# A change to a kernel

A Trainium2 kernel in raw Bass. Each change is traced through the code before it is run; then its result is given, and at the end why.

## The inputs

From the reference program:

~~~python
kernel_name = 'mk_adaln_d1_jaxref_r8_a32c88'
~~~

The reference program's inputs, by name, type and shape:

~~~text
L0_attn_hidden_states: float32 [4, 512, 512]
L0_attn_Wq: float32 [4096, 512]
L0_attn_Wkr: float32 [512, 512]
L0_attn_Wdk: float32 [512, 512]
L0_attn_Wupk: float32 [512, 512]
L0_attn_Wupv: float32 [1024, 512]
L0_attn_Wo: float32 [512, 4096]
L0_ffn_router_weight: float32 [64, 512]
L0_ffn_router_bias: float32 [64]
L0_ffn_expert_bias: float32 [64, 512]
L0_c: float32 [4, 512]
L0_wmod: float32 [512, 3072]
~~~

## The kernel

This version passes the check below. Parts that the changes do not touch are left out, as marked.

~~~python
from contextlib import ExitStack
import numpy as np
import concourse.bass as bass
from concourse import mybir
F32 = mybir.dt.float32
F32R = mybir.dt.float32r
ALU = mybir.AluOpType
ACT = mybir.ActivationFunctionType
P = 128
BATCH, SEQ, HID = 4, 512, 512
HEADS, KV, HD = 32, 8, 128
GROUP = HEADS // KV
LOW = 64
ROPE_HALF = 32
EXPERTS = 64
CH = HID // P
QT = SEQ // P
TILES = BATCH * QT
STEPS = BATCH * GROUP
NOPE = HD - 2 * ROPE_HALF
KVC = NOPE + HD
CAUSAL = P * QT * (QT + 1) // 2
SCALE = 1.0 / float(np.sqrt(np.float32(HD)))
EPS = 1e-5
MASKED = -1e30
LOWEST = -3e38
CHUNKS = ["wo0", "wo1", "wo2", "wo3", "wk", "wq0", "wv", "wq1", "wq2", "wq3"]
CHUNK_STEP = {1: [0, 1], 2: [2], 3: [3], 10: [4, 5], 11: [6], 12: [7], 13: [8], 14: [9]}
HALVES = [(3, 2), (1, 0)]
FIRST_CHUNKS = CHUNKS[4:]
def q_offset(qt):
    return P * qt * (qt + 1) // 2
KEY_ORDER = [0, 1, 3, 2]
KEY_OFFSET = {0: 0, 1: 512, 3: 896, 2: 1024}
class Mark:
    def __init__(self, ctx, nc, name, per=1, stride=STEPS, start=0):
        self.sem, self.per, self.stride, self.start = ctx.enter_context(nc.semaphore(name)), per, stride, start
    def up(self, instruction):
        instruction.then_inc(self.sem, 1)
    def wait(self, engine, t, n=None):
        g, k = t
        n = self.per if n is None else n
        constant = self.start + self.per * k + n
        if isinstance(g, int):
            value = self.per * self.stride * g + constant
            if value > 0:
                engine.wait_ge(self.sem, value)
        else:
            assert constant > 0
            engine.wait_ge(self.sem, g * (self.per * self.stride) + constant)
class Count:
    def __init__(self, ctx, nc, name):
        self.sem, self.value = ctx.enter_context(nc.semaphore(name)), 0
    def up(self, instruction, by=1):
        instruction.then_inc(self.sem, by)
        self.value += by
        return self.value
    def wait(self, engine, value=None):
        engine.wait_ge(self.sem, self.value if value is None else value)
def build(nc, A, out):
    pe, act, dve, pool, sp = nc.tensor, nc.scalar, nc.vector, nc.gpsimd, nc.sync
    ctx = ExitStack()
    with ctx:
        def mark(name, per=1, stride=STEPS, start=0):
            return Mark(ctx, nc, name, per, stride, start)
        def count(name):
            return Count(ctx, nc, name)
        F_RING, W_RING = 5, 4
        base = (nc.sbuf_base + 63) // 64 * 64
        class Region:
            def __init__(self, start):
                self.at = start
            def take(self, name, shape, dt=F32):
                t = nc.alloc_sbuf_tensor_at(name, shape, dt, offset=self.at)
                self.at += (4 * int(np.prod(shape[1:])) + 31) // 32 * 32
                return t
# ... lines 77 to 80 left out
        mask = whole.take("mask", [P, SEQ])
        y = whole.take("y", [P, TILES, HID])
        modT = whole.take("modT", [P, 2, CH, BATCH])
        stage = [whole.take(f"stage{i}", [P, HID]) for i in range(2)]
# ... lines 85 to 93 left out
        OT = [whole.take(f"OT_{p}", [P, GROUP, SEQ], F32R) for p in ("hi", "lo")]
        PT = [whole.take(f"PT_{p}", [P, CAUSAL], F32R) for p in ("hi", "lo")]
# ... lines 96 to 123 left out
        after2 = Region(lo_start + 2 * hT_bytes)
        h2 = [(after1 if i < F_RING - 1 else after2).take(f"h2_{i}", [P, HID]) for i in range(F_RING)]
        gate1, shift2, scale2, gate2 = [], [], [], []
        for b in range(BATCH):
            under = Region(hi_start + b * hT_bytes)
            for tiles, n in ((gate1, "gate1"), (shift2, "shift2"), (scale2, "scale2"), (gate2, "gate2")):
                tiles.append(under.take(f"{n}_{b}", [P, HID]))
        x_in, h2T = stage[0], stage[1]
        under_OT = Region(shared)
# ... lines 133 to 144 left out
        stats = under_probs1.take("stats", [P, QT, 6])
        mean_var = under_probs1.take("mean_var", [P, TILES, 2])
        ve = under_probs1.take("ve", [P, TILES])
        rstd = under_probs1.take("rstd", [P, TILES])
        power = under_probs1.take("power", [P, TILES])
        assert under_probs1.at <= probs_at[2]
        under_qT1 = Region(qT1_at)
# ... lines 152 to 157 left out
        bank = {n: ctx.enter_context(nc.psum_tensor(f"bank_{n}", [P, 512], F32))
                for n in ("ta", "tb", "s3", "s2", "s1", "q", "pv", "x")}
        wc_d = nc.dram_tensor("wc_scratch", [KV, P, CH, KVC], F32).ap()
        mod_d = nc.dram_tensor("mod_scratch", [4, BATCH, HID], F32).ap()
        d_ident = count("d_ident")
        d_const, d_c, d_wdk = count("d_const"), count("d_c"), count("d_wdk")
        d_x = [count(f"d_x{b}") for b in range(BATCH)]
        d_wmod = [count(f"d_wmod{j}") for j in range(6)]
        d_wup = [count(f"d_wup{i}") for i in range(2)]
        d_wc = [count(f"d_wc{i}") for i in range(4)]
        d_mod = [count(f"d_mod{i}") for i in range(2)]
        pe_mod, pe_comb, pe_xt, pe_modT = count("pe_mod"), count("pe_comb"), count("pe_xt"), count("pe_modT")
        act_pro, act_comb, act_h = count("act_pro"), count("act_comb"), count("act_h")
        dve_pro, dve_mod, dve_ln, dve_xn, dve_h = (count("dve_pro"), count("dve_mod"), count("dve_ln"),
                                                   count("dve_xn"), count("dve_h"))
        pool_ln, pool_h = count("pool_ln"), count("pool_h")
        x_tiles = A["x"].rearrange("(b j p) n -> b p j n", p=P, j=QT)
        wmod_v = A["wmod"].rearrange("(c p) (j n) -> j p c n", p=P, n=HID)
        def load_wmod(j):
            d_wmod[j].up(sp.dma_start(wmod[j][:], wmod_v[j]), 16)
        def load_wup(n):
            if n >= 2:
                pe_comb.wait(sp, CH * (n - 1))
            d_wup[n % 2].up(sp.dma_start(wup[n % 2][:], A["wup"][n]), 16)
        def load_x(b):
            d_x[b].up(sp.dma_start(y[:, QT * b:QT * b + QT, :], x_tiles[b]), 16)
        d_c.up(act.dma_start(c_in[:], A["c"]), 16)
        d_wdk.up(sp.dma_start(wdk[:], A["wdk"].rearrange("(c p) n -> p c n", p=P)), 16)
        load_wup(0)
        load_x(0)
# ... lines 188 to 194 left out
        act_pro.wait(dve)
        n = dve_pro.up(dve.tensor_scalar(c_exp[:], c_exp[:], 1.0, None, ALU.add))
        dve_pro.wait(dve, n)
        n = dve_pro.up(dve.reciprocal(c_exp[:], c_exp[:]))
        dve_pro.wait(dve, n)
        silu_ready = dve_pro.up(dve.tensor_tensor(c_silu[:], c_in[:], c_exp[:], ALU.mult))
        dve_pro.up(dve.memset(power[:], -0.5))
        power_ready = dve_pro.value
        def modulation(j):
            ps = bank["ta" if j % 2 == 0 else "tb"]
            dve_pro.wait(pe, silu_ready)
            d_wmod[j].wait(pe, 16)
# ... lines 207 to 219 left out
            elif j in (1, 4):
                mod_read.append(dve_mod.up(dve.tensor_scalar(where, ps[0:BATCH, :], 1.0, None, ALU.add)))
            else:
                if j == 5:
                    dve_mod.wait(dve, gate_read[0])
                dve_mod.up(dve.tensor_scalar(gate_a[:], ps[0:BATCH, :], 0.0, 2.0, ALU.is_ge, ALU.mult))
                dve_mod.wait(dve)
                mod_read.append(dve_mod.up(dve.scalar_tensor_tensor(
                    out=gate_b[:], in0=gate_a[:], scalar=-1.0, in1=ps[0:BATCH, :], op0=ALU.add, op1=ALU.mult)))
                dve_mod.wait(dve)
                dve_mod.up(dve.tensor_scalar(gate_b[:], gate_b[:], 0.25, None, ALU.max))
                dve_mod.wait(dve)
                gate_read.append(dve_mod.up(dve.scalar_tensor_tensor(
                    out=where, in0=gate_a[:], scalar=-1.0, in1=gate_b[:], op0=ALU.add, op1=ALU.mult)))
            mod_done.append(dve_mod.value)
        def store_modulation(j):
            act.wait_ge(dve_mod.sem, mod_done[j])
            d_mod[j % 2].up(act.dma_start(mod_d[j - 2], modrow[:, j % 2, :]), 16)
        mod_read, mod_done, gate_read = [], [], []
        def transpose_modulation():
            dve_mod.wait(pe)
            d_ident.wait(pe)
            for j in range(2):
                for c in range(CH):
                    o = (j * CH + c) * BATCH
                    mm = pe.transpose(bank["q"][:, o:o + BATCH], modrow[:, j, c * P:(c + 1) * P],
                                      ident[0:BATCH, 0:BATCH])
            pe_modT.up(mm)
            pe_modT.wait(dve)
            modT_ready.append(dve_pro.up(dve.tensor_copy(modT[:].rearrange("p j c b -> p (j c b)"),
                                                         bank["q"][:, 0:2 * CH * BATCH])))
        modT_ready = []
        def layer_norm(b):
# ... lines 253 to 262 left out
            s = slice(QT * b, QT * b + QT)
            n = pool_ln.up(pool.tensor_scalar(ve[:, s], mean_var[:, s, 1], EPS, None, ALU.add))
            pool_ln.wait(pool, n)
            n = pool_ln.up(pool.tensor_tensor(rstd[:, s], ve[:, s], power[:, s], ALU.pow))
            pool_ln.wait(dve, n)
            for j in range(QT):
                i = QT * b + j
                m = dve.tensor_scalar(y[:, i, :], y[:, i, :], mean_var[:, i, 0:1], rstd[:, i:i + 1],
                                      ALU.subtract, ALU.mult)
            dve_xn.up(m)
        def transpose_h(n):
            b, c = n // CH, n % CH
            ps = bank["s1" if n % 2 == 0 else "pv"]
            dve_xn.wait(pe, b + 1)
            if n >= 2:
# ... lines 278 to 286 left out
            dve_h.up(dve.tensor_scalar(h_raw[n % 2][:], ps[:], modT[:, 1, c, b:b + 1], modT[:, 0, c, b:b + 1],
                                       ALU.mult, ALU.add))
            dve_h.wait(act, n + 1)
            if c == 0 and b >= 2:
# ... lines 291 to 320 left out
        COMBINED = KV // 2 * CH
        COMBINE_BANKS = ["s3", "s2"] * (COMBINED // 2 - 1) + ["ta", "tb"]
        act_w = mark("act_w", 1, len(CHUNKS))
        pool_w = mark("pool_w", 1, len(CHUNKS))
        d_w = [ctx.enter_context(nc.semaphore(f"d_w{i}")) for i in range(2)]
        parts = [2 if c == "wk" else 1 for c in CHUNKS]
        FIRST = len(FIRST_CHUNKS)
        def chunk_event(i):
            return FIRST + i
        def dma_value(g, i):
            per = sum(parts[j] for j in range(i % 2, len(CHUNKS), 2))
            before = sum(parts[4 + j] for j in range(i % 2, FIRST, 2))
            local = sum(parts[j] for j in range(i % 2, i + 1, 2))
            return g * (16 * per) + 16 * (before + local)
        def first_dma_value(i):
            return 16 * sum(parts[4 + j] for j in range(i % 2, i + 1, 2))
        def chunk_load(g, name, slot, free):
            free()
            to = stage[slot]
            if name.startswith("wo"):
                src = A["wo"][bass.ts(g * GROUP + int(name[2]), P), :]
                sp.dma_start(to[:], src).then_inc(d_w[slot], 16)
            elif name.startswith("wq"):
                src = A["wq"][bass.ts(g * GROUP + int(name[2]), P), :]
                sp.dma_start(to[:], src).then_inc(d_w[slot], 16)
            elif name == "wv":
                src = wc_rows[bass.ts(g, P), :].rearrange("p (c k) -> p c k", c=CH)[:, :, NOPE:KVC]
                sp.dma_start(to[:].rearrange("p (c k) -> p c k", c=CH), src).then_inc(d_w[slot], 16)
            else:
                cols = to[:].rearrange("p (a k) -> p a k", k=2 * ROPE_HALF)
                rope = A["wkr"][bass.ts(g, P), :].rearrange("p (a k) -> p a k", k=ROPE_HALF)
                sp.dma_start(cols[:, :, 0:ROPE_HALF], rope).then_inc(d_w[slot], 16)
                nope = wc_rows[bass.ts(g, P), :].rearrange("p (c k) -> p c k", c=CH)[:, :, 0:NOPE]
                for_c = to[:].rearrange("p (c a k) -> p c a k", c=CH, a=2)[:, :, :, ROPE_HALF:2 * ROPE_HALF]
                sp.dma_start(for_c, nope.rearrange("p c (a k) -> p c a k", a=2)).then_inc(d_w[slot], 16)
        wc_rows = wc_d.rearrange("g p c k -> (g p) (c k)")
        def chunk_target(name):
            n = int(name[2]) if name[-1].isdigit() else 0
            flat = {"wo": lambda w: wo[w][:, n, :],
                    "wq": lambda w: wq[w][:, n].rearrange("p c d -> p (c d)"),
                    "wk": lambda w: wk[w][:].rearrange("p c d -> p (c d)"),
                    "wv": lambda w: wv[w][:].rearrange("p c d -> p (c d)")}[name[:2]]
            return flat(0), flat(1)
        def chunk_split(name, slot, landed, event, free):
            hi, lo = chunk_target(name)
            act.wait_ge(d_w[slot], landed)
            free()
            act_w.up(act.activation(hi, stage[slot][:], ACT.Copy))
            act_w.wait(pool, event)
            pool_w.up(pool.tensor_tensor(lo, stage[slot][:], hi.bitcast(F32), ALU.subtract))
# ... lines 371 to 400 left out
        def passes(hi_lo_a, hi_lo_b):
            return [(hi_lo_a[0], hi_lo_b[1]), (hi_lo_a[1], hi_lo_b[0]), (hi_lo_a[0], hi_lo_b[0])]
        def unit_of(t):
            return t[0], t[1] // GROUP
        def before(t, n=1):
            return t[0], t[1] - n
        def q_proj(t):
# ... lines 408 to 410 left out
            if b == 0:
                i = CHUNKS.index(f"wq{h}")
                shift = 0 if k < STEPS else 1
                pool_w.wait(pe, (g, len(CHUNKS) * (shift - 1) + chunk_event(i)), 1)
            for c in range(CH):
# ... lines 416 to 419 left out
        def q_rope(t):
            pe_qp.wait(dve, t)
            pool_q.wait(dve, before(t))
            dve.tensor_tensor(rot_c[:], bank["q"][:], cos_t[:], ALU.mult)
            dve.tensor_tensor(rot_s[0:64, :], bank["q"][64:128, :], sin_t[64:128, :], ALU.mult)
            dve_r.up(dve.tensor_tensor(rot_s[64:128, :], bank["q"][0:64, :], sin_t[0:64, :], ALU.mult))
            dve_r.wait(pool, t)
            pool_a.up(pool.tensor_tensor(rot_c[:], rot_c[:], rot_s[:], ALU.add))
        def q_split(t):
            hi, lo = qT[t[1] % 2]
            pool_a.wait(act, t)
            pe_s.wait(act, before(t, 2))
            act_q.up(act.activation(hi[:], rot_c[:], ACT.Copy))
            act_q.wait(pool, t)
            pool_q.up(pool.tensor_tensor(lo[:], rot_c[:], hi[:].bitcast(F32), ALU.subtract))
        def project(u, weights, chunk):
            g, b = u
            if b % BATCH == 0:
                shift = 0 if b < BATCH else 1
                pool_w.wait(pe, (g, len(CHUNKS) * (shift - 1) + chunk_event(CHUNKS.index(chunk))), 1)
            for c in range(CH):
                for n, (w, x) in enumerate(passes(weights, hT)):
                    mm = pe.matmul(bank["x"][:], w[:, c, :], x[:, (b % BATCH) * CH + c, :],
                                   start=(c == 0 and n == 0), stop=(c == CH - 1 and n == 2))
            return mm
        def k_proj(u):
            dve_y.wait(pe, before(u, 2))
            pe_k.up(project(u, wk, "wk"))
        def v_proj(u):
            act_kn.wait(pe, u)
            pe_v.up(project(u, wv, "wv"))
        def v_raw(u):
            pe_v.wait(act, u)
            act_k.wait(act, u)
            pool_k.wait(act, u)
            act_vraw.up(act.activation(kv_raw[:], bank["x"][:], ACT.Copy))
        def k_rope(u):
            ps = bank["x"]
            pe_k.wait(dve, u)
            dve.tensor_tensor(kv_raw[:], ps[:], cos_t[:], ALU.mult)
            dve.tensor_tensor(kv_rot[0:32, :], ps[64:96, :], sin_t[64:96, :], ALU.mult)
            dve_kr.up(dve.tensor_tensor(kv_rot[64:96, :], ps[0:32, :], sin_t[0:32, :], ALU.mult))
            dve_kr.wait(pool, u)
            pool_ka.up(pool.tensor_tensor(kv_raw[:], kv_raw[:], kv_rot[:], ALU.add))
        def k_nope(u):
            pool_ka.wait(act, u)
            act.activation(kv_raw[32:64, :], bank["x"][32:64, :], ACT.Copy)
            act_kn.up(act.activation(kv_raw[96:128, :], bank["x"][96:128, :], ACT.Copy))
        def k_split(u):
            act_kn.wait(act, u)
            pe_s.wait(act, (u[0], GROUP * u[1] - 1))
            act_k.up(act.activation(kT[0][:], kv_raw[:], ACT.Copy))
            act_k.wait(pool, u)
            pool_k.up(pool.tensor_tensor(kT[1][:], kv_raw[:], kT[0][:].bitcast(F32), ALU.subtract))
        def v_transpose(u):
            act_vraw.wait(pe, u)
            for j in range(QT):
                mm = pe.transpose(bank["x"][:, j * P:(j + 1) * P], kv_raw[:, j * P:(j + 1) * P], ident[:])
            pe_vt.up(mm)
        v_flat = [w[:].rearrange("p j d -> p (j d)") for w in v]
        def v_split_hi(u):
            pe_vt.wait(act, u)
            pe_pv.wait(act, (u[0], GROUP * u[1] - 1))
            act_v.up(act.activation(v_flat[0], bank["x"][:], ACT.Copy))
        def v_split_lo(u):
            act_v.wait(dve, u)
            dve_v.up(dve.tensor_tensor(v_flat[1], bank["x"][:], v_flat[0].bitcast(F32), ALU.subtract))
        score_bank = {3: bank["s3"][:, 0:512], 2: bank["s2"][:, 0:384], 1: bank["s1"][:, 0:256],
                      0: bank["s1"][:, 256:384]}
        QUERY_ORDER = [3, 2, 1, 0]
        def scores(t, middle=lambda: None):
            pool_q.wait(pe, t)
            if t[1] % GROUP == 0:
                pool_k.wait(pe, unit_of(t))
            dve_s.wait(pe, before(t))
            for qt in QUERY_ORDER:
                for n, (q, k) in enumerate(passes(qT[t[1] % 2], kT)):
                    mm = pe.matmul(score_bank[qt], q[:, qt * P:(qt + 1) * P], k[:, 0:(qt + 1) * P],
                                   start=(n == 0), stop=(n == 2))
                pe_s.up(mm)
                if qt == 2:
                    middle()
        def row(t, qt):
            return probs[t[1] % 2][:, q_offset(qt):q_offset(qt + 1)]
        def mask_and_max(t, half):
            m = t[1] % 2
            for qt in HALVES[half]:
                if qt:
                    pe_s.wait(dve, t, 4 if qt == 1 else 4 - qt)
                    dve.memset(wait_slot[:, qt:qt + 1], 0.0)
                ins = dve.tensor_tensor_reduce(row(t, qt), score_bank[qt], mask[:, SEQ - (qt + 1) * P:], 1.0, LOWEST,
                                               ALU.add, ALU.max, row_max[m][:, qt:qt + 1])
            dve_s.up(ins)
            dve_s.wait(dve, t, half + 1)
            cols = slice(HALVES[half][1], HALVES[half][0] + 1)
            dve_nm.up(dve.tensor_scalar(neg_max[m][:, cols], row_max[m][:, cols], -SCALE, None, ALU.mult))
        def exponentials(t, half):
            m = t[1] % 2
            dve_nm.wait(act, t, half + 1)
            for qt in HALVES[half]:
                ins = act.activation(row(t, qt), row(t, qt), ACT.Exp, bias=neg_max[m][:, qt:qt + 1], scale=SCALE,
                                     accum_out=row_sum[m][:, qt:qt + 1])
            act_exp.up(ins)
        def invert_sums(t, half):
            m = t[1] % 2
            cols = slice(HALVES[half][1], HALVES[half][0] + 1)
            act_exp.wait(dve, t, half + 1)
            dve_ri.up(dve.reciprocal(row_inv[m][:, cols], row_sum[m][:, cols]))
        def normalise(t, half):
            dve_ri.wait(act, t, half + 1)
            for qt in HALVES[half]:
                ins = act.activation(row(t, qt), row(t, qt), ACT.Copy, scale=row_inv[t[1] % 2][:, qt:qt + 1])
            if half:
                act_norm.up(ins)
        T_PARTS = [("ta", [0]), ("tb", [1, 3]), ("ta", [2])]
# ... lines 535 to 547 left out
        def part_range(n):
            keys = T_PARTS[n][1]
            start = KEY_OFFSET[keys[0]]
            return start, sum((QT - kb) * P for kb in keys)
        def split_part(t, n):
            at, size = part_range(n)
            pe_t.wait(act, t, n + 1)
            act_t.up(act.activation(PT[0][:, at:at + size], bank[T_PARTS[n][0]][:, 0:size], ACT.Copy))
            act_t.wait(dve, t, n + 1)
            dve_t.up(dve.tensor_tensor(PT[1][:, at:at + size], bank[T_PARTS[n][0]][:, 0:size],
                                       PT[0][:, at:at + size].bitcast(F32), ALU.subtract))
        def values(t, first_unit=False):
            h = t[1] % GROUP
            dve_t.wait(pe, t)
            if h == 0:
                dve_v.wait(pe, unit_of(t))
                dve_y.wait(pe, before(unit_of(t)), 3)
            else:
                dve_o.wait(pe, before(t))
            for kb in KEY_ORDER:
                for n, (a, p) in enumerate(passes(v, PT)):
                    mm = pe.matmul(bank["pv"][:, kb * P:SEQ], a[:, kb, :],
                                   p[:, KEY_OFFSET[kb]:KEY_OFFSET[kb] + (QT - kb) * P],
                                   start=(kb == 0 and n == 0), stop=(kb == KEY_ORDER[-1] and n == 2))
            pe_pv.up(mm)
        def o_split_hi(t):
            pe_pv.wait(act, t)
            act_o.up(act.activation(OT[0][:, t[1] % GROUP, :], bank["pv"][:], ACT.Copy))
        def o_split_lo(t):
            h = t[1] % GROUP
            act_o.wait(dve, t)
            dve_o.up(dve.tensor_tensor(OT[1][:, h, :], bank["pv"][:], OT[0][:, h, :].bitcast(F32), ALU.subtract))
        def out_proj(u, last=False, tiles=range(QT)):
            dve_o.wait(pe, (u[0], GROUP * u[1] + GROUP - 1))
            if u[1] == 0:
                pool_w.wait(pe, (u[0], chunk_event(3)), 1)
            for j in tiles:
                ps = bank["pv" if j % 2 == 0 else "x"]
                if j == 1 and not last:
                    dve_v.wait(pe, (u[0], u[1] + 1))
                if j >= 2:
                    dve_y.wait(pe, u, j - 1)
                if last:
                    pe.matmul(ps[:], ident[:], y[:, TILES - QT + j, :], start=True, stop=False)
                for h in range(GROUP):
                    for n, (o, w) in enumerate(passes(OT, wo)):
                        mm = pe.matmul(ps[:], o[:, h, j * P:(j + 1) * P], w[:, h, :],
                                       start=(h == 0 and n == 0 and not last), stop=(h == GROUP - 1 and n == 2))
                pe_op.up(mm)
        def add_out(u, tiles=range(QT)):
            for j in tiles:
                ps = bank["pv" if j % 2 == 0 else "x"]
                i = (u[1] % BATCH) * QT + j
                pe_op.wait(dve, u, j + 1)
                dve_y.up(dve.tensor_tensor(y[:, i, :], ps[:], y[:, i, :], ALU.add))
        def gate_out(j):
            ps = bank["pv" if j % 2 == 0 else "x"]
            pe_op.wait(dve, last_unit, j + 1)
            if j == 0:
                d_rows[BATCH - 1].wait(dve, 64)
            dve_y.up(dve.tensor_tensor(y[:, TILES - QT + j, :], ps[:], gate1[BATCH - 1][:], ALU.mult))
        final, last_unit = (KV - 1, STEPS - 1), (KV - 1, BATCH - 1)
        class Tiles:
            def __init__(self, name):
                self.sem = ctx.enter_context(nc.semaphore(name))
            def up(self, instruction):
                instruction.then_inc(self.sem, 1)
            def wait(self, engine, i):
                if i >= 0:
                    engine.wait_ge(self.sem, min(i, TILES - 1) + 1)
        (gated, x1, stat, aggregated, with_eps, root, normed, scaled, shifted, transposed, h2T_copy, logits_done,
         bias, minus_max, exp_done, top_done, replaced, chosen, weighed, wT, wT_copy, mix_done, mixed, gated2,
         out_done) = (Tiles(f"f_{n}") for n in (
             "gated", "x1", "stat", "aggregated", "with_eps", "root", "normed", "scaled", "shifted", "transposed",
             "h2T", "logits", "bias", "minus_max", "exp", "top", "replaced", "chosen", "weighed", "wT", "wT_copy",
             "mix", "mixed", "gated2", "out"))
        d_xin, d_router = count("d_xin"), count("d_router")
        d_rows = [count(f"d_rows{b}") for b in range(BATCH)]
        d_out = [count(f"d_out{i}") for i in range(F_RING)]
        x_rows = A["x"].rearrange("(i p) n -> i p n", p=P)
        out_rows = out.rearrange("(i p) n -> i p n", p=P)
        def real(stage):
            def run(i, *args):
                if 0 <= i < TILES:
                    stage(i, *args)
            return run
        @real
        def ffn_load(i):
            b = i // QT
            if i == 0:
                pool_w.wait(sp, (KV - 1, chunk_event(3)), 1)
                pe_qp.wait(sp, (KV - 1, GROUP - 1))
                d_router.up(sp.dma_start(experts[:], A["eb"]), 16)
                d_router.up(sp.dma_start(router[:], A["rw"]), 16)
                d_router.up(sp.dma_start(router_bias[:], A["rb"].broadcast_to([P, EXPERTS])), 16)
            x1.wait(sp, i - 1)
            d_xin.up(sp.dma_start(x_in[:], x_rows[i]), 16)
            if i % QT == 0:
                load_rows(b + 1)
        def load_rows(b):
            if b < BATCH:
                pe_qp.wait(sp, (KV - 1, GROUP * b + GROUP - 1))
                for n, tiles in enumerate((gate1, shift2, scale2, gate2)):
                    d_rows[b].up(sp.dma_start(tiles[b][:], mod_d[n, b:b + 1, :].broadcast_to([P, HID])), 16)
        @real
        def ffn_gate(i):
            b, j = i // QT, i % QT
            if b == BATCH - 1:
                return
            d_rows[b].wait(pool, 64)
            dve_y.wait(pool, (KV - 1, b), j + 1)
            gated.up(pool.tensor_tensor(y[:, i, :], y[:, i, :], gate1[b][:], ALU.mult))
        @real
        def ffn_x1(i):
            if i < TILES - QT:
                gated.wait(dve, i)
            else:
                dve_y.wait(dve, last_unit, i - (TILES - QT) + 1)
            d_xin.wait(dve, 16 * (i + 1))
            x1.up(dve.tensor_tensor(y[:, i, :], y[:, i, :], x_in[:], ALU.add))
        @real
        def ffn_stats(i):
            m = i % F_RING
            x1.wait(dve, i)
            mixed.wait(dve, i - F_RING)
            stat.up(dve.bn_stats(bn6[m][:], y[:, i, :]))
            stat.wait(dve, i)
            aggregated.up(dve.bn_aggr(small[m][:, 0:2], bn6[m][:]))
            aggregated.wait(pool, i)
            with_eps.up(pool.tensor_scalar(small[m][:, 2:3], small[m][:, 1:2], EPS, None, ALU.add))
            with_eps.wait(pool, i)
            root.up(pool.tensor_tensor(small[m][:, 3:4], small[m][:, 2:3], minus_half[:], ALU.pow))
        @real
        def ffn_norm(i, with_pool=True):
            b, m = i // QT, i % F_RING
            if i % QT == 0:
                d_rows[b].wait(dve, 64)
            if i in (0, F_RING - 1):
                pe_qp.wait(dve, (KV - 1, (2 if i == 0 else 3) * GROUP - 1))
            if i >= F_RING:
                d_out[m].wait(dve, 16 * (i // F_RING))
            mean, rstd_i = small[m][:, 0:1], small[m][:, 3:4]
            if with_pool:
                root.wait(dve, i)
                normed.up(dve.tensor_scalar(h2[m][:], y[:, i, :], mean, rstd_i, ALU.subtract, ALU.mult))
                normed.wait(pool, i)
                scaled.up(pool.tensor_tensor(h2[m][:], h2[m][:], scale2[b][:], ALU.mult))
                scaled.wait(pool, i)
                shifted.up(pool.tensor_tensor(h2[m][:], h2[m][:], shift2[b][:], ALU.add))
            else:
                aggregated.wait(dve, i)
                scaled.up(dve.scalar_tensor_tensor(out=h2[m][:], in0=y[:, i, :], scalar=mean, in1=scale2[b][:],
                                                   op0=ALU.subtract, op1=ALU.mult))
                root.wait(dve, i)
                scaled.wait(dve, i)
                shifted.up(dve.scalar_tensor_tensor(out=h2[m][:], in0=h2[m][:], scalar=rstd_i, in1=shift2[b][:],
                                                    op0=ALU.mult, op1=ALU.add))
        @real
        def ffn_transpose(i, ps):
            shifted.wait(pe, i)
            for c in range(CH):
                mm = pe.transpose(bank[ps][:, c * P:(c + 1) * P], h2[i % F_RING][:, c * P:(c + 1) * P], ident[:])
            transposed.up(mm)
        @real
        def ffn_h2T(i, ps):
            transposed.wait(act, i)
            logits_done.wait(act, i - 1)
            h2T_copy.up(act.activation(h2T[:], bank[ps][:], ACT.Copy))
        @real
        def ffn_logits(i, ps):
            h2T_copy.wait(pe, i)
            d_router.wait(pe, 48)
            for c in range(CH):
                mm = pe.matmul(bank[ps][:, 0:EXPERTS], h2T[:, c * P:(c + 1) * P], router[:, c, :],
                               start=(c == 0), stop=(c == CH - 1))
            logits_done.up(mm)
        @real
        def ffn_bias(i, ps):
            s, w = small[i % F_RING], i % W_RING
            logits_done.wait(dve, i)
            chosen.wait(dve, i - W_RING)
            d_router.wait(dve, 48)
            bias.up(dve.tensor_tensor_reduce(logit[w][:], bank[ps][:, 0:EXPERTS], router_bias[:], 1.0, LOWEST,
                                             ALU.add, ALU.max, s[:, 4:5]))
            bias.wait(dve, i)
            minus_max.up(dve.tensor_scalar(s[:, 5:6], s[:, 4:5], -1.0, None, ALU.mult))
        @real
        def ffn_exp(i):
            s, w = small[i % F_RING], i % W_RING
            minus_max.wait(act, i)
            exp_done.up(act.activation(logit[w][:], logit[w][:], ACT.Exp, bias=s[:, 5:6], accum_out=s[:, 6:7]))
        @real
        def ffn_top(i):
            s, w, t8 = small[i % F_RING], i % W_RING, top8[i % F_RING]
            exp_done.wait(dve, i)
            weighed.wait(dve, i - W_RING)
            dve.reciprocal(s[:, 7:8], s[:, 6:7])
            top_done.up(dve.max(t8[:], logit[w][:]))
            top_done.wait(dve, i)
            replaced.up(dve.match_replace(rest[w][:], t8[:], logit[w][:], 0.0))
            replaced.wait(dve, i)
            chosen.up(dve.tensor_tensor(rest[w][:], logit[w][:], rest[w][:], ALU.subtract))
            chosen.wait(dve, i)
            wT.wait(dve, i - W_RING)
            weighed.up(dve.tensor_scalar(weight[w][:], rest[w][:], s[:, 7:8], 0.0, ALU.mult, ALU.add,
                                         accum_out=s[:, 8:9]))
        @real
        def ffn_weights_T(i, ps):
            weighed.wait(pe, i)
            wT.up(pe.transpose(bank[ps][0:EXPERTS, 0:P], weight[i % W_RING][:], ident[:]))
        @real
        def ffn_weights_copy(i, ps):
            wT.wait(act, i)
            mix_done.wait(act, i - W_RING)
            wT_copy.up(act.activation(weightT[i % W_RING][:], bank[ps][0:EXPERTS, 0:P], ACT.Copy))
        @real
        def ffn_mix(i, ps):
            wT_copy.wait(pe, i)
            mix_done.up(pe.matmul(bank[ps][:], weightT[i % W_RING][:], experts[:], start=True, stop=True))
        @real
        def ffn_out(i, ps):
            b, m = i // QT, i % F_RING
            mix_done.wait(dve, i)
            shifted.wait(dve, i)
            mixed.up(dve.scalar_tensor_tensor(out=h2[m][:], in0=h2[m][:], scalar=small[m][:, 8:9],
                                              in1=bank[ps][:], op0=ALU.mult, op1=ALU.add))
            mixed.wait(pool, i)
            gated2.up(pool.tensor_tensor(h2[m][:], h2[m][:], gate2[b][:], ALU.mult))
            gated2.wait(pool, i)
            out_done.up(pool.tensor_tensor(h2[m][:], h2[m][:], y[:, i, :], ALU.add))
            out_done.wait(sp, i)
            d_out[m].up(sp.dma_start(out_rows[i], h2[m][:]), 16)
        def step(g, k, last=False, first=False):
            t, u = (g, k), (g, k // GROUP)
            h = k % GROUP
            has1, has3 = not last or k + 1 < STEPS, not last or k + 3 < STEPS
            more = not last or u[1] + 1 < BATCH
            nxt1, nxt3, prev, un = (g, k + 1), (g, k + 3), (g, k - 1), (g, u[1] + 1)
            nxt2 = (g, k + 2)
            has2 = not last or k + 2 < STEPS
            n = k - GROUP - 1 if last and k > GROUP else None
            transpose_part(t, 0)
            transpose_part(t, 1)
            if has1:
                if n is not None:
                    bias.wait(pe, n - 3)
                    wT_copy.wait(pe, n - 4)
                    mixed.wait(pe, n - 5)
                scores(nxt1, middle=lambda: transpose_part(t, 2))
            else:
                transpose_part(t, 2)
            if has3:
                if n is not None:
                    h2T_copy.wait(pe, n - 2)
                q_proj(nxt3)
            if h == 0 and not first:
                out_proj(before(u))
            if more and h == 1:
                k_proj(un)
            if more and h == 2:
                v_proj(un)
            if more and h == 3:
                v_transpose(un)
            if n is not None:
                dve_s.wait(pe, nxt1 if has1 else t)
                ffn_logits(n - 2, "s2")
                ffn_weights_T(n - 3, "s1")
                ffn_mix(n - 4, "s3")
            values(t)
            if n is not None:
                dve_r.wait(pe, nxt3 if has3 else final)
                h2T_copy.wait(pe, n - 2)
                ffn_transpose(n - 1, "q")
            split_part(t, 0)
            split_part(t, 1)
            if n is not None:
                ffn_exp(n - 3)
                ffn_h2T(n - 2, "q")
            if not first:
                o_split_hi(prev)
            if h == 0:
                v_split_hi(u)
            if more and h == 2:
                k_nope(un)
            if more and h == 3:
                v_raw(un)
            if has2 and not first:
                q_split(nxt2)
            if has1:
                mask_and_max(nxt1, 0)
            split_part(t, 2)
            if has1:
                exponentials(nxt1, 0)
                mask_and_max(nxt1, 1)
            if not first:
                o_split_lo(prev)
            if h == 0:
                v_split_lo(u)
            if more and h == 2:
                k_split(un)
            if n is not None:
                ffn_top(n - 3)
                ffn_norm(n - 1)
            if has1:
                exponentials(nxt1, 1)
                for half in (0, 1):
                    invert_sums(nxt1, half)
                    normalise(nxt1, half)
            split_chunks(g, k, last)
            if has3:
                q_rope(nxt3)
            if more and h == 1:
                k_rope(un)
            if h == 0 and not first:
                add_out(before(u))
            if n is not None:
                ffn_bias(n - 2, "s2")
                ffn_weights_copy(n - 3, "s1")
                ffn_out(n - 4, "s3")
            if n is not None:
                ffn_x1(n)
                ffn_stats(n)
            if last and k >= GROUP:
                ffn_gate(k - GROUP)
                ffn_load(k - GROUP)
        def split_chunks(g, k, last):
            for i in CHUNK_STEP.get(k, []):
                name = CHUNKS[i]
                if last and i >= 4:
                    continue
                def free(name=name):
                    if name[:2] == "wo":
                        pe_pv.wait(act, (g, 0))
                    elif name == "wv":
                        pe_v.wait(act, (g, BATCH - 1))
                    elif name == "wk":
                        pe_k.wait(act, (g, BATCH - 1))
                    else:
                        pe_qp.wait(act, (g, STEPS - GROUP + int(name[2])))
                chunk_split(name, i % 2, dma_value(g, i), (g, chunk_event(i)), free)
        def group_loads(g, last=False):
            for i, name in enumerate(CHUNKS):
                if last and i >= 4:
                    break
                def stage_free(i=i):
                    pool_w.wait(sp, (g, chunk_event(i) - 2), 1)
                chunk_load(g if i < 4 else g + 1, name, i % 2, stage_free)
        zero = (0, 0)
        rot_clear = dve_pro.up(dve.memset(kv_rot[:], 0.0))
        half_ready = dve_pro.up(dve.memset(minus_half[:], -0.5))
        def split_first(i):
            chunk_split(FIRST_CHUNKS[i], i % 2, first_dma_value(i), (0, i), lambda: None)
        def load_first(i):
            def stage_free():
                if i >= 2:
                    pool_w.wait(sp, (0, i - 2), 1)
                if FIRST_CHUNKS[i] in ("wk", "wv"):
                    for w in d_wc:
                        w.wait(sp, 16)
            chunk_load(0, FIRST_CHUNKS[i], i % 2, stage_free)
        def key_start():
            pool_h.wait(pe, CH)
            k_proj(zero)
            dve_pro.wait(dve, rot_clear)
            d_const.wait(dve, 48)
            k_rope(zero)
        def key_end():
            k_nope(zero)
            k_split(zero)
        def query(n):
            if n == 0:
                dve_pro.wait(pe, modT_ready[0])
            q_proj((0, n))
            q_rope((0, n))
        def query_end(n):
            if n == 1:
                dve_mod.wait(act, mod_done[5])
            q_split((0, n))
        def first_scores():
            dve_h.wait(pe, BATCH * CH - 1)
            act_comb.wait(pe, COMBINED - 2)
            scores(zero)
            for w in d_mod:
                w.wait(dve, 32)
            for half in (0, 1):
                mask_and_max(zero, half)
                exponentials(zero, half)
            for half in (0, 1):
                invert_sums(zero, half)
                normalise(zero, half)
        def combine_late(i):
            for j in (4, 5):
                dve_mod.wait(pe, mod_read[j])
            combine(i)
        C, M, H, W = combine, modulation, transpose_h, split_first
        for stage_, *args in (
                (layer_norm, 0), (C, 0), (C, 1), (C, 2), (C, 3), (M, 0), (M, 1), (transpose_modulation,),
                (H, 0), (H, 1), (layer_norm, 1), (C, 4), (H, 2), (H, 3), (W, 0),
                (C, 5), (H, 4), (C, 6), (H, 5), (W, 1), (C, 7), (H, 6), (H, 7),
                (key_start,), (M, 2), (layer_norm, 2), (key_end,), (W, 2), (C, 8), (C, 9), (store_modulation, 2),
                (H, 8), (v_proj, zero), (v_raw, zero), (H, 9), (M, 3), (W, 3), (v_transpose, zero), (query, 0),
                (store_modulation, 3), (H, 10), (layer_norm, 3), (C, 10), (query_end, 0), (H, 11), (M, 4), (W, 4),
                (C, 11), (H, 12), (store_modulation, 4), (M, 5), (query, 1), (C, 12), (H, 13), (store_modulation, 5),
                (query_end, 1), (C, 13), (H, 14), (W, 5), (H, 15), (first_scores,), (query, 2), (combine_late, 14),
                (query_end, 2), (combine_late, 15)):
            stage_(*args)
        load_first(0)
        load_first(1)
        load_wmod(2)
        for dst, name in ((cos_t, "cos"), (sin_t, "sin"), (mask, "mask")):
            d_const.up(sp.dma_start(dst[:], A[name]), 16)
        load_x(2)
        load_wmod(3)
        load_first(2)
        load_wup(2)
        load_x(3)
        load_first(3)
        load_wmod(4)
        load_wmod(5)
        load_wup(3)
        load_first(4)
        load_first(5)
        pool_h.wait(pe)
        act_comb.wait(pe)
        dve_h.wait(pe)
        act_h.wait(dve)
        pool_h.wait(dve)
        pe_mod.wait(act)
        for w in d_wc:
            w.wait(act)
            w.wait(sp)
        dve_pro.wait(pool, half_ready)
        dve_y.wait(dve, (0, -1))
        step(0, 0, first=True)
        with nc.Fori(0, KV - 1) as g:
            group_loads(g)
            for k in range(1, STEPS + 1):
                step(g, k)
        group_loads(KV - 1, last=True)
        load_rows(0)
        for k in range(1, STEPS):
            step(KV - 1, k, last=True)
        o_split_hi(final)
        o_split_lo(final)
        for n in range(TILES - GROUP - 1, TILES + 4):
            j = n - (TILES - GROUP - 1)
            if j < QT:
                out_proj(last_unit, tiles=[j], last=True)
                gate_out(j)
            ffn_exp(n - 3)
            ffn_h2T(n - 2, "q")
            ffn_top(n - 3)
            ffn_norm(n - 1, False)
            bias.wait(pe, n - 3)
            ffn_logits(n - 2, "s2")
            wT_copy.wait(pe, n - 4)
            ffn_weights_T(n - 3, "s1")
            mixed.wait(pe, n - 5)
            ffn_mix(n - 4, "s3")
            h2T_copy.wait(pe, n - 2)
            ffn_transpose(n - 1, "q")
            ffn_bias(n - 2, "s2")
            ffn_weights_copy(n - 3, "s1")
            ffn_out(n - 4, "s3")
            ffn_x1(n)
            ffn_stats(n)
            ffn_gate(n + 1)
            ffn_load(n + 1)
        for w in d_out:
            w.wait(sp)
def kernel(L0_attn_hidden_states, L0_attn_Wq, L0_attn_Wkr, L0_attn_Wdk, L0_attn_Wupk, L0_attn_Wupv, L0_attn_Wo,
           L0_ffn_router_weight, L0_ffn_router_bias, L0_ffn_expert_bias, L0_c, L0_wmod):
    import concourse.bacc as bacc
    from concourse.bass_utils import run_bass_kernel_spmd
    def lay(a, shape=None):
        a = np.ascontiguousarray(a)
        return a if shape is None else a.reshape(shape)
    upk = np.asarray(L0_attn_Wupk).reshape(KV, NOPE, HID)
    upv = np.asarray(L0_attn_Wupv).reshape(KV, HD, HID)
    up = np.concatenate([upk, upv], axis=1).reshape(KV // 2, 2 * KVC, CH, P).transpose(0, 3, 2, 1)
    inv_freq = 1.0 / 10000.0 ** (np.arange(0, HD, 2, dtype=np.float32) / HD)
    freqs = np.outer(np.arange(SEQ, dtype=np.float32), inv_freq)
    emb = np.concatenate([freqs, freqs], axis=-1)
    sign = np.concatenate([np.ones(HD // 2, np.float32), -np.ones(HD // 2, np.float32)])[:, None]
    causal = np.zeros((P, SEQ), np.float32)
    causal[:, SEQ - P:] = np.where(np.tril(np.ones((P, P), bool)), 0.0, MASKED)
    arrays = {
        "x": lay(L0_attn_hidden_states, (BATCH * SEQ, HID)),
        "c": lay(np.asarray(L0_c).T.reshape(CH, P, BATCH).transpose(1, 0, 2)),
        "wmod": lay(L0_wmod),
        "wq": lay(np.asarray(L0_attn_Wq).reshape(HEADS, HD, CH, P).transpose(0, 3, 2, 1), (HEADS * P, HID)),
        "wkr": lay(np.asarray(L0_attn_Wkr).reshape(KV, 2 * ROPE_HALF, CH, P).transpose(0, 3, 2, 1),
                   (KV * P, CH * 2 * ROPE_HALF)),
        "wdk": lay(L0_attn_Wdk),
        "wup": lay(up),
        "wo": lay(np.asarray(L0_attn_Wo).T),
        "rw": lay(np.asarray(L0_ffn_router_weight).T.reshape(CH, P, EXPERTS).transpose(1, 0, 2)),
        "rb": lay(L0_ffn_router_bias, (1, EXPERTS)),
        "eb": lay(L0_ffn_expert_bias),
        "cos": lay(np.cos(emb).astype(np.float32).T),
        "sin": lay(np.sin(emb).astype(np.float32).T * sign),
        "mask": causal,
        "ident": np.eye(P, dtype=np.float32),
    }
    nc = bacc.Bacc("TRN2", target_bir_lowering=False, num_devices=1)
    aps = {n: nc.dram_tensor(f"in_{n}", a.shape, F32, kind="ExternalInput").ap() for n, a in arrays.items()}
    out = nc.dram_tensor("out_y", (BATCH * SEQ, HID), F32, kind="ExternalOutput").ap()
    build(nc, aps, out)
    r = run_bass_kernel_spmd(nc, [{f"in_{n}": a for n, a in arrays.items()}], core_ids=[0])
    return r.results[0]["out_y"].reshape(BATCH, SEQ, HID)
~~~

## The check

Each version is built for the chip and then run in the instruction-level simulator with its race detector on. The run must end, and the outputs must be finite and agree with the reference within bounds. A version can fail by a data race, a semaphore race, a deadlock, NaN or inf, wrong values, a read of memory that it has not written, or a refusal by the build. The simulator fills memory that was never written with NaN and refuses most reads of bytes that still belong to an earlier tile.

## Change 1, to the kernel above

~~~diff
--- before.py
+++ after.py
@@ -765,16 +765,16 @@
             wT_copy.wait(pe, i)
             mix_done.up(pe.matmul(bank[ps][:], weightT[i % W_RING][:], experts[:], start=True, stop=True))
         @real
-        def ffn_out(i, ps):
+        def ffn_out(i, ps, by=pool):
             b, m = i // QT, i % F_RING
             mix_done.wait(dve, i)
             shifted.wait(dve, i)
             mixed.up(dve.scalar_tensor_tensor(out=h2[m][:], in0=h2[m][:], scalar=small[m][:, 8:9],
                                               in1=bank[ps][:], op0=ALU.mult, op1=ALU.add))
-            mixed.wait(pool, i)
-            gated2.up(pool.tensor_tensor(h2[m][:], h2[m][:], gate2[b][:], ALU.mult))
-            gated2.wait(pool, i)
-            out_done.up(pool.tensor_tensor(h2[m][:], h2[m][:], y[:, i, :], ALU.add))
+            mixed.wait(by, i)
+            gated2.up(by.tensor_tensor(h2[m][:], h2[m][:], gate2[b][:], ALU.mult))
+            gated2.wait(by, i)
+            out_done.up(by.tensor_tensor(h2[m][:], h2[m][:], y[:, i, :], ALU.add))
             out_done.wait(sp, i)
             d_out[m].up(sp.dma_start(out_rows[i], h2[m][:]), 16)
         def step(g, k, last=False, first=False):
@@ -989,14 +989,13 @@
             step(KV - 1, k, last=True)
         o_split_hi(final)
         o_split_lo(final)
-        for n in range(TILES - GROUP - 1, TILES + 4):
+        for n in range(TILES - GROUP - 1, TILES):
             j = n - (TILES - GROUP - 1)
-            if j < QT:
-                out_proj(last_unit, tiles=[j], last=True)
-                gate_out(j)
             ffn_exp(n - 3)
             ffn_h2T(n - 2, "q")
             ffn_top(n - 3)
+            if j:
+                gate_out(j - 1)
             ffn_norm(n - 1, False)
             bias.wait(pe, n - 3)
             ffn_logits(n - 2, "s2")
@@ -1006,6 +1005,8 @@
             ffn_mix(n - 4, "s3")
             h2T_copy.wait(pe, n - 2)
             ffn_transpose(n - 1, "q")
+            if j < QT:
+                out_proj(last_unit, tiles=[j], last=True)
             ffn_bias(n - 2, "s2")
             ffn_weights_copy(n - 3, "s1")
             ffn_out(n - 4, "s3")
@@ -1013,6 +1014,38 @@
             ffn_stats(n)
             ffn_gate(n + 1)
             ffn_load(n + 1)
+        a, b, c, d = range(TILES - QT, TILES)
+        ffn_norm(d, False)
+        ffn_h2T(c, "q")
+        ffn_exp(b)
+        mixed.wait(pe, a - 1)
+        ffn_mix(a, "s3")
+        bias.wait(pe, b)
+        ffn_logits(c, "s2")
+        ffn_transpose(d, "ta")
+        ffn_top(b)
+        ffn_h2T(d, "ta")
+        ffn_bias(c, "s2")
+        wT_copy.wait(pe, a)
+        ffn_weights_T(b, "s1")
+        ffn_logits(d, "tb")
+        ffn_exp(c)
+        ffn_weights_copy(b, "s1")
+        ffn_out(a, "s3")
+        ffn_bias(d, "tb")
+        ffn_mix(b, "pv")
+        ffn_top(c)
+        ffn_exp(d)
+        ffn_weights_T(c, "x")
+        ffn_weights_copy(c, "x")
+        ffn_out(b, "pv", dve)
+        ffn_mix(c, "q")
+        ffn_top(d)
+        ffn_weights_T(d, "s2")
+        ffn_weights_copy(d, "s2")
+        ffn_out(c, "q", dve)
+        ffn_mix(d, "ta")
+        ffn_out(d, "ta", dve)
         for w in d_out:
             w.wait(sp)
 def kernel(L0_attn_hidden_states, L0_attn_Wq, L0_attn_Wkr, L0_attn_Wdk, L0_attn_Wupk, L0_attn_Wupv, L0_attn_Wo,
~~~

### Trace

1. The hunks in order.
 - `ffn_out` gains `by=pool`. The `gated2` and `out_done` instructions and their waits move to `by`, on buffers `h2[m]`, `gate2[b]` and `y`.
 - The tail loop becomes `range(TILES - GROUP - 1, TILES)`, n = 11..15, j = 0..4. `out_proj`/`gate_out` leave the loop head.
 - `gate_out(j - 1)` now sits after `ffn_top`.
 - `out_proj(j)` now sits after `ffn_transpose`, on banks pv and x and semaphores `pe_op` and `dve_y`.
 - A hand-written drain for tiles a, b, c, d = 12, 13, 14, 15 uses banks s3, s2, s1, q, ta, tb, pv and x. Three of its `ffn_out` calls use `dve`.

2. Loop coverage. n = 11 issues `out_proj` j=0 and no gate. n = 12 issues `gate_out(0)` and `out_proj` j=1. n = 15 issues `gate_out(3)` and no projection. `ffn_x1(12)` waits `dve_y` for one gate, which was issued earlier in the same iteration. `ffn_x1(15)` waits for four, and `gate_out(3)` precedes it. `out_proj` j=3 waits `dve_y.wait(pe, u, 2)`, that is `gate_out(1)`, from n = 13. The counts agree.

3. Work left after n = 15. Done are x1 and stats through 15, norm and transpose through 14, logits and bias through 13, exp, top and weight copy through 12, and mix and out through 11. The drain supplies norm and transpose 15, h2T 14–15, exp and top 13–15, logits and bias 14–15, weights 13–15, and mix and out 12–15. Each appears once, in increasing tile order, so each `Tiles` total reaches 16.

4. Does the drain's queue order deadlock?
 - PE: mix12, logits14, transpose15, wT13, logits15, mix13, wT14, mix14, wT15, mix15.
 - ACT: h2T14, exp13, h2T15, exp14, copy13, exp15, copy14, copy15.
 - DVE: norm15, top13, bias14, out12, bias15, top14, out13, top15, out14, out15.
 
 PE logits15 needs h2T15, which needs logits14 and exp13. PE mix13 needs copy13 behind exp14, which needs bias14, which needs top13 and logits14. ACT exp15 needs bias15, which needs logits15. ACT copy14 needs wT14, which needs top14. Every dependency is issued ahead, so there is no cycle.

5. Banks in the drain.
 - ta and tb: PE passed `dve_t.wait(pe, t)` in `values(final)`, so the split reads are over.
 - pv and x: transpose15 waits `shifted` 15. That follows `aggregated` 15, then `x1` 15, then `dve_y.wait(dve, last_unit, ... )` at four gates, so both gate reads are complete.
 - q for mix14: logits14 waited `h2T_copy` 14.
 - ta for mix15: logits15 waited `h2T_copy` 15.
 - s2 for wT15: `weighed` 15 comes after `bias.wait(dve, i)` with i = 14 on DVE.
 - s3 for mix12: `mixed.wait(pe, a - 1)`.
 - s1 for wT13: `wT_copy.wait(pe, a)`.
 
 No bank is overwritten early.

6. Operands. `dve.tensor_tensor` on `h2`, `gate2` and `y` has SBUF operands at partition 0, which is legal. `d_rows[3]` was waited by DVE in `ffn_norm(12)`, so `gate2[3]` has landed for DVE. The read of `y` for tiles 13–15 by DVE follows DVE's own waits on x1.

7. Does `gated2` keep one incrementer at a time? `gated2` and `out_done` each hold a single semaphore, and `wait` asks for i+1. Tile 12 goes through Pool: `gated2.up` brings it to 13, Pool waits ≥ 13, then `out_done.up` and SP waits ≥ 13. Tile 13 goes through DVE: `gated2.up` is meant to be the 14th and `out_done.up` the 14th. For this to hold, DVE's tile-13 increment must come after Pool's tile-12 increment.

8. Search for that order. After `mixed` 12, DVE runs bias15 (waits `logits_done`, `chosen`, `d_router`, `bias`), top14 (waits `exp_done`, `weighed`, `top_done`, `replaced`, `chosen`, `wT`), then out13 (waits `mix_done` 13, `shifted` 13 and its own `mixed` 13). Of these, `shifted` and `mixed` for these tiles are incremented by DVE; `mix_done`, `logits_done` and `wT` come from PE, and `exp_done` from ACT. PE and ACT between them wait on no Pool result of tile 12. The last Pool result DVE needs is `root` 15, queued on Pool before tile 12's `gated2`. Nothing therefore orders Pool's 13th increment before DVE's.

9. Consequence. With `gated2` at 12, DVE's tile-13 increment can raise it to 13, and Pool's `gated2.wait(by, 12)` can be met by the wrong increment. In the same way SP's `out_done` ≥ 13 for tile 12 could be met by DVE's tile-13 add, and `out_rows[12]` would be stored early. The Trainium skill's overview states that the engines are independent and synchronise only through semaphores. This is a wait that different increments can meet.

10. Did moving `gate_out` remove another order? `scaled` is incremented by Pool through tile 9 (`ffn_norm(n - 1)` at step k = 15) and by DVE from tile 10 (`ffn_norm(10, False)` at n = 11). Before the change, `gate_out(0)` came first on DVE and waited `pe_op` from an `out_proj` that PE issued after `ffn_transpose(9)`, which waits `shifted` 9. That placed Pool's `scaled` 9 before DVE's `scaled` 10.

11. Now at n = 11, j = 0, `if j:` skips the gate. Between norm 9 and norm 10, DVE waits on `logits_done` 8, `mix_done` 6, `gated` 10 (Pool, issued in step 14), `act_o` of the final step (PE `values`, ahead of transpose 9), `exp_done` 8, `d_out[0]` at 32 (tile 5) and `aggregated` 10 (its own). None of them implies Pool's `scaled` 9. `root.wait(dve, i)` would, but stands after the first `scaled.up`. So Pool's `scaled.wait(pool, 9)`, value 10, can be met by DVE's tile-10 increment: the same fault, met earlier in the run. The `shifted` increment of tile 10 follows `root` 10, which is queued on Pool behind `shifted` 9.

12. Weighing. Space, operand legality, banks and progress all close. Two unordered handovers of a shared semaphore from Pool to DVE remain: `scaled` at tiles 9/10, then `gated2` and `out_done` at tiles 12/13. The missing order is there on every schedule, even if timing normally favours the right values; early use of `h2` would only be a result of it. The forecast is that the race detector reports a semaphore race, first on `scaled` or else on `gated2`/`out_done`.

Verdict before the run: it fails with a semaphore race (chance of passing: 6 in 100).

### Result

The version failed with a semaphore race.

~~~text
SemaphoreRace: DVE (I-7073) increments semaphore 177:f_scaled from 10 to 11 and is not ordered after Pool (I-7015)'s wait for it >= 10, which can be met by Pool (I-7013) (incremented it to 10) and also by this update: on hardware the wait may pass after either.
~~~

## Trying a fix

Steps 10 and 11 found it: I-7073 is tile 10's `scaled.up` on DVE, while Pool's I-7015 waits for tile 9's value 10, supplied by I-7013. The repair orders DVE after `shifted` 9. Steps 8 and 9 found the same slip in `gated2` and `out_done`, mended too.

~~~diff
--- before.py
+++ after.py
@@ -697,4 +697,5 @@
             else:
                 aggregated.wait(dve, i)
+                shifted.wait(dve, i - 1)
                 scaled.up(dve.scalar_tensor_tensor(out=h2[m][:], in0=y[:, i, :], scalar=mean, in1=scale2[b][:],
                                                    op0=ALU.subtract, op1=ALU.mult))
@@ -773,4 +774,5 @@
                                               in1=bank[ps][:], op0=ALU.mult, op1=ALU.add))
             mixed.wait(by, i)
+            out_done.wait(by, i - 1)
             gated2.up(by.tensor_tensor(h2[m][:], h2[m][:], gate2[b][:], ALU.mult))
             gated2.wait(by, i)
~~~

Pool's `shifted` 9 follows its `scaled` wait, so DVE's tile-10 increments come after both. Pool's `out_done` 12 follows its `gated2` wait, so tile 13's increments on DVE are ordered too. Both added waits name instructions issued earlier, whose inputs are also earlier, so no cycle appears. No count or buffer changes. The remaining risk is an order in the new drain that the first race hid. Chance of passing: 88 in 100.

The patched version passed the check.

The run confirms that the two waits leave no race in the check; it was not run on a chip. The patch cures the fault. `out_done.wait(by, i - 1)` was not tested alone. It gives up DVE's tile-13 gating overlapping Pool's tile-12 gating and add; on Pool tiles it makes Pool wait until its own add of the tile before has completed, which the handover does not need. SP's wait for tile 12's `out_done` is covered because DVE's tile-13 increment now comes after the increment which that wait counts. By the code, `root.wait(dve, i)` placed before the first `scaled.up` would also order `scaled`, untested.

## Why change 1 failed

The rule is that a wait must not be satisfiable by different increments, unless the uncounted one is ordered after the wait or after the increments it counted. It comes from the message and the checker. Before the change, `gate_out(0)` at the loop head supplied that order for `scaled`; `gated2` and `out_done` were incremented by Pool alone.

For `scaled` and `gated2`, harm on a chip is unclear: an early wait frees only Pool's next elementwise instruction over the same partitions. By the Trainium skill's GPSIMD page each core finishes its share first; whether its writes have landed is left open here. For `out_done` an early wait does harm: if DVE's tile-13 add completes before Pool's tile-12 add, SP may store `out_rows[12]` from `h2` before the tile-12 add is done.

The trace in hindsight. The forecast was right. Steps 10 and 11 decided it. Step 3 is false in one clause: not each `Tiles` total reaches 16, since `gated` stops at 12 (`ffn_gate` returns for the last batch) and `normed` at 10 (only the Pool form of `ffn_norm` raises it). No wait asks for more of either, so the forecast does not suffer. Step 11's list of DVE waits leaves out some, such as `shifted` 6 in `ffn_out(6)`; none implies Pool's `scaled` 9, so its finding holds.

The result settles which race is reported first. The second fault, `gated2` and `out_done` at tiles 12/13, was not reported by any run: the first run stopped at `f_scaled`, and the patched version orders both places. It rests on steps 8 and 9 and the code.

To carry over. Where one engine takes over incrementing a shared semaphore from another, look at every wait on it, on any engine, that the new increment could meet early. The new increment must be ordered, directly or through other engines, after that wait or after the increments that it counts. A change that moves a wait away from such a point, or that makes a new one, calls for this check.
